# A change to a kernel

A Trainium2 kernel in raw Bass. Each change is traced through the code before it is run; then its result is given, and at the end why.

## The inputs

From the reference program:

~~~python
kernel_name = 'mk_perceiver_d2_seqx_r8_098fa1'
~~~

The reference program's inputs, by name, type and shape:

~~~text
x: float32 [2, 32, 512]
ctx_4096: float32 [2, 512, 512]
L0_xattn_Wq: float32 [512, 4096]
L0_xattn_bq: float32 [4096]
L0_xattn_Wkv: float32 [512, 2048]
L0_xattn_bkv: float32 [2048]
L0_xattn_Wo: float32 [4096, 512]
L0_xattn_bo: float32 [512]
L0_attn_w_gate: float32 [1376, 512]
L0_attn_w_up: float32 [1376, 512]
L0_attn_w_down: float32 [512, 1376]
L0_ffn_w12: float32 [1024, 512]
L0_ffn_b12: float32 [1024]
L0_ffn_w3: float32 [512, 512]
L0_ffn_b3: float32 [512]
L1_xattn_Wq: float32 [512, 4096]
L1_xattn_Wk: float32 [512, 1024]
L1_xattn_Wv: float32 [512, 1024]
L1_xattn_Wo: float32 [4096, 512]
L1_xattn_q_norm_w: float32 [128]
L1_xattn_k_norm_w: float32 [128]
L1_attn_Wq: float32 [512, 512]
L1_attn_Wk: float32 [512, 128]
L1_attn_Wv: float32 [512, 128]
L1_attn_Wo: float32 [512, 512]
L1_ffn_W: float32 [512, 512]
L1_ffn_b: float32 [512]
~~~

## The kernel

This version passes the check below. Parts that the changes do not touch are left out, as marked.

~~~python
from contextlib import ExitStack
import numpy as np
import concourse.bass as bass
from concourse import mybir
F32 = mybir.dt.float32
F32R = mybir.dt.float32r
BF16 = mybir.dt.bfloat16
U32 = mybir.dt.uint32
ALU = mybir.AluOpType
ACT = mybir.ActivationFunctionType
AX = mybir.AxisListType.X
P = 128
B, L, D = 2, 32, 512
T = B * L
S = 512
KT = D // P
NH, NKV, HD = 32, 8, 128
G = NH // NKV
NP = NKV // 2
I1 = 1376
IT = -(-I1 // P)
# ... lines 22 to 25 left out
AH, AKV, AD = 32, 8, 16
SCALE = 1.0 / float(np.sqrt(HD))
LN_EPS, RMS_EPS, BIT_EPS = 1e-5, 1e-6, 1e-5
NEG = -1e30
# ... lines 30 to 36 stand in the diff
        a = np.asarray(a)
        a = a if a.dtype == np.uint32 else np.ascontiguousarray(a, np.float32).view(np.uint32)
        full = np.zeros((P, a.shape[1]), np.uint32)
        full[:a.shape[0]] = a
        at[name] = (sum(c.shape[1] for c in cols), a.shape[1])
        cols.append(full)
    put("ident", np.eye(P))
# ... lines 44 to 47 left out
    inv = (1.0 / np.float32(10000.0) ** (np.arange(0, AD, 2, dtype=np.float32) / np.float32(AD))).astype(np.float32)
# ... lines 49 to 51 left out
    q, k = np.arange(P)[:, None] % T, np.arange(T)[None, :]
    put("mask", np.where((q // L == k // L) & (q % L >= k % L), 0.0, NEG))
# ... lines 54 to 61 stand in the diff
        out, n = [], 0
        for k in spread:
            out.append(fill[n:n + k])
            n += k
        out.append(fill[n:])
        return out
    loops = {}
    for p in range(NP):
        if p < NP - 1:
            fill = [("Q", 0, p + 1)] + [("K", 0, p + 1, i) for i in range(4)] + [("QT", 0, p + 1)]
            fill += [("V", 0, p + 1, i) for i in range(4)]
            loops[0, p] = attention(0, p, fill)
        else:
            fill = [("wg", t) for t in range(IT)] + [("wu", t) for t in range(IT)]
            loops[0, p] = attention(0, p, fill, (4, 4, 4, 3, 3))
        order += sum(loops[0, p], [])
    def context1(p):
        k, v, kt = [[(n, 1, p, i) for i in range(4)] for n in ("K", "V", "KT")]
        return [k[0], v[0], k[1], v[1], kt[0], k[2], v[2], kt[1], k[3], v[3], kt[2], kt[3]]
    order += [("x", 1)]
    search = context1(0) + [("wd", t) for t in range(IT)] + context1(1)
    search += [("w12", t) for t in range(8)] + [("w3", t) for t in range(4)]
    order += search
    order += [("sT", 0), ("sT", 1), ("x", 2), ("hT",), ("x", 3)]
    order += [("Q", 1, 0), ("LN", 1, 0), ("QT", 1, 0), ("LT", 1, 0), ("LS", 1, 0)]
    c3 = context1(3)
    extra = {0: [("bB",)] + context1(2) + [("bb",)], 1: [("bW", r) for r in range(KT)] + c3[:5], 2: c3[5:], 3: []}
    for p in range(NP):
# ... lines 90 to 96 stand in the diff
        gap = loops[1, p] = attention(1, p, fill, spread)
        for u in range(4):
            order += gap[u] + [("LP", p, u)]
        order += gap[4] + gap[5]
    order += [("x", 4), ("aQ",), ("aQT",), ("aKT",), ("aP", 0), ("aP", 1), ("aOT",), ("x", 5), ("bX",)]
    return order, loops, search
def perceiver(nc, cst, at, x, ctx_4096, L0_xattn_Wq, L0_xattn_bq, L0_xattn_Wkv, L0_xattn_bkv, L0_xattn_Wo,
# ... lines 104 to 106 left out
    order, loops, search = bank_plan()
    use = {name: i for i, name in enumerate(order)}
    WQ, WO = (L0_xattn_Wq, L1_xattn_Wq), (L0_xattn_Wo, L1_xattn_Wo)
    with ExitStack() as stack:
        def sb(name, shape, dt=F32):
            return stack.enter_context(nc.sbuf_tensor(name, shape, dt))
        def ps(name, shape=(P, 512)):
            return stack.enter_context(nc.psum_tensor(name, list(shape), F32))
        def sem(name):
            return stack.enter_context(nc.semaphore(name))
        bankA = [ps(f"bankA{i}") for i in range(NA)]
        bankS = ps("bankS", (P, 2, 512))
        bankTO = ps("bankTO", (P, 2, 512))
        bankT, bankO = bankTO[:, 0, :], bankTO[:, 1, :]
        bankW = ps("bankW")
        ncst = cst.shape[1]
        csts = sb("csts", [P, ncst])
        def const(name, rows=P):
            o, n = at[name]
            return csts[0:rows, o:o + n]
        ident, ones = const("ident"), const("ones").broadcast_to([P, P])
        ctx_hi, ctx_lo = sb("ctx_hi", [P, KT, B * S], F32R), sb("ctx_lo", [P, KT, B * S], F32R)
        wk_in, wv_in = sb("wk_in", [P, KT, 2 * HD]), sb("wv_in", [P, KT, 2 * HD])
        wk_hi, wk_lo = sb("wk_hi", [P, KT, 2 * HD], F32R), sb("wk_lo", [P, KT, 2 * HD], F32R)
        wv_hi, wv_lo = sb("wv_hi", [P, KT, 2 * HD], F32R), sb("wv_lo", [P, KT, 2 * HD], F32R)
        wq_sb = sb("wq_sb", [P, KT, 8 * HD])
        wo_sb = sb("wo_sb", [P, 8, D])
        KLEN = S + L
# ... lines 135 to 141 stand in the diff
        bqs = sb("bqs", [P, NH])
        qkw = sb("qkw", [P, 1])
        brow = sb("brow", [5, D])
        xres, xn = sb("xres", [T, D]), sb("xn", [T, D])
        xT = sb("xT", [P, KT, T])
        knat = sb("knat", [P, 2, 512])
        small = sb("small", [P, 160])
# ... lines 149 to 156 left out
        dT = late[:, 0:IT * D].rearrange("p (t n) -> p t n", t=IT)
        w3T = late[:, IT * D:(IT + 4) * D].rearrange("p (k n) -> p k n", k=KT)
        w12T = wo_sb[:, :, :].rearrange("p a n -> p (a n)").rearrange("p (k n) -> p k n", k=KT)
        ctx_in = wo_sb
        aWq = late[:, 0:KT * D].rearrange("p (k n) -> p k n", k=KT)
        aWkv = late[:, KT * D:KT * D + KT * 256].rearrange("p (k n) -> p k n", k=KT)
        aWo = late[:, 3072:3072 + KT * D].rearrange("p (k n) -> p k n", k=KT)
        bW = late[:, 5120:5120 + KT * D].rearrange("p (k n) -> p k n", k=KT)
# ... lines 165 to 167 left out
        qnat = work[:, 2368:2368 + 512]
# ... lines 169 to 173 left out
        sT = knat[:, :, :].rearrange("p a b -> p (a b)")[:, 0:IT * T].rearrange("p (t n) -> p t n", t=IT)
        o = 0
        free = {}
        for name, n in (("aqk", 384), ("akx", 256), ("aqT", 256), ("akb", 2048), ("aP", 1024), ("aPT", 1024),
                        ("avb", 256), ("rc", 384), ("rs", 384), ("by", 512), ("bx", 512), ("bxT", T * KT // 2), ("xTT", KT * P)):
            free[name] = kv[:, o:o + n]
            o += n
        aqk, akx, aqT, aP, by, bx = [free[n] for n in ("aqk", "akx", "aqT", "aP", "by", "bx")]
        akb = free["akb"].rearrange("p (j h n) -> p j h n", j=2, h=2)
        aPT = free["aPT"].rearrange("p (m t) -> p m t", m=8)
        avb = free["avb"].rearrange("p (k d) -> p k d", k=AKV)
# ... lines 185 to 192 stand in the diff
        vl = work[0:L, 4160:5184].rearrange("p (r b n) -> p r b n", r=2, b=B)
        def bias_seed(pe, dst, r, **kw):
            return pe.matmul(dst, ident[0:5, r:r + 1].broadcast_to([5, T]), brow[:, :], **kw)
        def sm(o, n=1, rows=P):
            return small[0:rows, o:o + n]
        d_cst, d_x, d_rows = sem("d_cst"), sem("d_x"), sem("d_rows")
        d_ctx = [sem(f"d_ctx{i}") for i in range(4)]
        d_wk, d_wv, d_wq, d_wo, d_late, d_out = [sem(n) for n in ("d_wk", "d_wv", "d_wq", "d_wo", "d_late", "d_out")]
        d_st = [sem(f"d_st{i}") for i in range(STG)]
        a_full = sem("a_full")
        scores_done, pt_done, o_done, w_done = [sem(n) for n in ("scores_done", "pt_done", "o_done", "w_done")]
        gate_done, up_done = sem("gate_done"), sem("up_done")
        a_free = [sem(f"a_free{i}") for i in range(NA)]
        hi_done, exp_done, pt_copied, silu_done, ss_done = [
            sem(n) for n in ("hi_done", "exp_done", "pt_copied", "silu_done", "ss_done")]
        ctx_hi_done, act_chain = sem("ctx_hi_done"), sem("act_chain")
        lo_done, rstd_done, krstd_done, pool_chain = [
            sem(n) for n in ("lo_done", "rstd_done", "krstd_done", "pool_chain")]
        negmax_done, probs_done, o_copied, x_done, xn_done, stat_done, dve_chain, w_read, exp_sum_read = [
# ... lines 212 to 219 stand in the diff
        def full(eng, name):
            eng.wait_ge(a_full, use[name] + 1)
# ... lines 222 to 226 left out
        stage_order = [n for n in order if n[0] in ("wg", "wu", "wd", "w12", "w3")]
        staged = {n: i for i, n in enumerate(stage_order)}
        def tile_rows(t):
            return min(P, I1 - t * P)
        splits = [(0, p) for p in range(NP)] + [(1, p) for p in range(NP)]
        kv_loads = [(0, p) for p in range(NP)] + [(1, 0), (1, 1), (1, 2), ("lat", 0), ("lat", 1), (1, 3),
                                                  ("lat", 2), ("lat", 3)]
        load_at = {n: i for i, n in enumerate(kv_loads)}
        def unit(layer, p, u):
            return (layer * NP + p) * 4 + u
        block = stack.enter_context(nc.Block())
        @block.sync
        def _(sp):
            def load_kv(n):
                layer, p = n
                i = load_at[n]
                if i:
                    prev = kv_loads[i - 1]
                    if prev[0] == "lat":
                        full(sp, ("LN", 1, prev[1]))
                    else:
                        sp.wait_ge(lo_done, 2 * (splits.index(prev) + 1))
                        sp.wait_ge(hi_done, 2 * (splits.index(prev) + 1))
                c = slice(2 * HD * p, 2 * HD * (p + 1))
# ... lines 251 to 253 left out
                    wk, wv = L1_xattn_Wk[:, c], L1_xattn_Wv[:, c]
                sp.dma_start(wk_in[:, :, :], wk.rearrange("(k p) n -> p k n", p=P)).then_inc(d_wk, 16)
# ... lines 256 to 262 stand in the diff
                if (layer, p) == (0, 0):
                    full(sp, ("ctx", 7))
                elif p == 0:
                    sp.wait_ge(h_done, 1)
                else:
                    sp.wait_ge(w_done, layer * (NP + 2) + p)
                sp.dma_start(wo_sb[:, :, :], WO[layer][8 * HD * p:8 * HD * (p + 1), :]
                             .rearrange("(h p) n -> p h n", p=P)).then_inc(d_wo, 16)
# ... lines 271 to 278 stand in the diff
                    dst = dst.rearrange("p (a n) -> p a n", a=4)[:, :, 0:r]
                    src = L0_attn_w_down[:, t * P:t * P + r].rearrange("(a p) n -> p a n", p=P)
# ... lines 281 to 284 left out
                sp.dma_start(dst, src).then_inc(d_st[i % STG], 16)
            for h, d in enumerate(d_ctx):
                sp.dma_start(ctx_in[:, 2 * h:2 * h + 2, :], ctx_4096[h // 2, (h % 2) * 256:(h % 2 + 1) * 256, :]
                             .rearrange("(t p) d -> p t d", p=P)).then_inc(d, 16)
            load_wq(0, 0)
# ... lines 290 to 292 left out
            load_wq(0, 1)
            load_kv((0, 2))
            load_wq(0, 2)
            load_wo(0, 1)
            load_kv((0, 3))
            load_wq(0, 3)
            for n in stage_order[:STG]:
# ... lines 300 to 306 stand in the diff
            load_kv((1, 1))
            for n in stage_order[2 * IT + STG:3 * IT + STG]:
                load_stage(n)
# ... lines 310 to 315 stand in the diff
            for dst, src in ((bW, L1_ffn_W), (aWq, L1_attn_Wq), (aWkv[:, :, 0:128], L1_attn_Wk),
                             (aWkv[:, :, 128:256], L1_attn_Wv), (aWo, L1_attn_Wo)):
                sp.dma_start(dst, src.rearrange("(k p) n -> p k n", p=P)).then_inc(d_late, 16)
            load_wq(1, 1)
            load_kv(("lat", 1))
            load_wq(1, 2)
# ... lines 322 to 324 left out
            load_wq(1, 3)
# ... lines 326 to 328 left out
            sp.wait_ge(x_done, 1)
            sp.dma_start(out.rearrange("b l d -> (b l) d"), xres[:, :]).then_inc(d_out, 16)
            sp.wait_ge(d_out, 16)
        @block.tensor
        def _(pe):
            turn = [0]
            def take(name):
                assert order[turn[0]] == name, (order[turn[0]], name)
# ... lines 337 to 341 left out
            def ctx_tile(t):
# ... lines 343 to 346 left out
                a = take(("ctx", t))
                for k in range(KT):
                    mm = pe.transpose(a[:, k * P:(k + 1) * P], ctx_in[:, t, k * P:(k + 1) * P], ident)
                mm.then_inc(a_full, 1)
            def turn_x(n, src=None):
                a = take(n)
                src = xn if src is None else src
# ... lines 354 to 360 stand in the diff
                pe.wait_ge(d_wq, 16 * (layer * NP + p + 1))
                if p == 0:
                    emptied(pe, ("x", 3 * layer))
                a = take(("Q", layer, p))
                for k in range(KT):
                    for h in range(2):
                        mm = pe.matmul(a[h * T:(h + 1) * T, :], xT[:, k, :], wq_sb[:, k, h * 512:(h + 1) * 512],
                                       start=(k == 0), stop=(k == KT - 1))
                mm.then_inc(a_full, 1)
            def turn_queries(layer, p):
                emptied(pe, ("Q", layer, p))
                a = take(("QT", layer, p))
                for g in range(G):
                    mm = pe.transpose(a[:, g * P:(g + 1) * P], qnat[:, g * P:(g + 1) * P], ident)
# ... lines 375 to 387 left out
            def keys0(p, i):
# ... lines 389 to 395 left out
                thrice(a[:, :], lambda n, k: (wk_hi, wk_lo)[n][:, k, j * HD:(j + 1) * HD],
                       lambda n, k: ctx_of(n, k, slice(b * S, (b + 1) * S))).then_inc(a_full, 1)
# ... lines 398 to 446 left out
            def weight_tile(name):
                kind, t = name
                i = staged[name]
                pe.wait_ge(d_st[i % STG], 16 * (i // STG + 1))
# ... lines 451 to 459 left out
            def general(name):
# ... lines 461 to 483 left out
                elif kind == "bb":
                    bias_seed(pe, take(name)[0:T, :], 4, start=True, stop=True).then_inc(a_full, 1)
                else:
                    weight_tile(name)
            def scores(layer, p, u):
# ... lines 489 to 502 left out
                mm = pe.matmul(bankS[:, n % 2, :], q, kT_of(slot)[:, j, b, 0:S], start=True, stop=True)
                mm.then_inc(scores_done, 1)
            def turn_probs(layer, p, u):
# ... lines 506 to 509 left out
                for k in range(4):
                    mm = pe.transpose(bankT[:, k * P:(k + 1) * P], Pr[:, n % 2, k * P:(k + 1) * P], ident)
                mm.then_inc(pt_done, 1)
                if layer:
                    a = take(("LP", p, u))
                    pe.transpose(a[0:L, 0:P], Pr[:, n % 2, S:KLEN], ident).then_inc(a_full, 1)
            def outputs(layer, p, u):
# ... lines 517 to 523 left out
                if n:
                    pe.wait_ge(o_copied, n)
                o = bankO[:, 0:P]
                c = slice(j * HD, (j + 1) * HD)
# ... lines 528 to 531 left out
                    emptied(pe, ("LP", p, u))
                    mm = pe.matmul(o, vl[:, p % 2, b, c], PTl[0:L, n % 2, :], start=False, stop=True)
                mm.then_inc(o_done, 1)
# ... lines 535 to 545 stand in the diff
                if heads[-1] == 7:
                    if p == NP - 1 and not layer:
                        mm = bias_seed(pe, bankW[0:T, :], 0, start=False, stop=True)
                    mm.then_inc(w_done, 1)
            def cross(layer, p):
# ... lines 551 to 570 left out
                if p == NP - 1:
                    wo_sum(layer, p, range(4))
                outputs(layer, p, 3)
                f(5)
                if p == NP - 1:
# ... lines 576 to 586 stand in the diff
            for i in range(4):
                by_token(("V", 0, 0, i), (wv_hi, wv_lo), 1)
            for p in range(NP):
                cross(0, p)
            turn_norm(1)
            emptied(pe, ("x", 1))
            pe.wait_ge(exp_done, 4 * NP)
            pe.wait_ge(pt_copied, 4 * NP)
            for w, dst, s, names in ((gT, bankS, gate_done, "wg"), (uT, bankTO, up_done, "wu")):
                emptied(pe, (names, IT - 2))
                emptied(pe, (names, IT - 1))
# ... lines 598 to 607 left out
            for n, ts in enumerate((range(8), range(8, IT))):
                a = take(("sT", n))
                for t in ts:
                    r = tile_rows(t)
                    mm = pe.transpose(a[0:r, (t % 8) * T:(t % 8 + 1) * T], gs[:, t * P:t * P + r], ident[0:T, 0:T])
                mm.then_inc(a_full, 1)
            emptied(pe, ("sT", 0))
# ... lines 615 to 625 stand in the diff
            emptied(pe, ("w12", 7))
            emptied(pe, ("w12", 6))
            for h in range(2):
                bias_seed(pe, bankS[h * T:(h + 1) * T, 0, :], 1 + h, start=True, stop=False)
            for k in range(KT):
                for h in range(2):
                    mm = pe.matmul(bankS[h * T:(h + 1) * T, 0, :], xT[:, k, :], w12T[:, k, h * 512:(h + 1) * 512],
                                   start=False, stop=(k == KT - 1))
            mm.then_inc(h_done, 1)
            pe.wait_ge(s_done, 2)
            turn_x(("hT",), qnat)
# ... lines 637 to 644 stand in the diff
                               start=(k == 1), stop=(k >= 2))
            mm.then_inc(w_done, 1)
            turn_norm(3)
            for name in (("Q", 1, 0), ("LN", 1, 0), ("QT", 1, 0), ("LT", 1, 0), ("LS", 1, 0)):
                general(name)
            for p in range(NP):
                cross(1, p)
            turn_norm(4)
# ... lines 653 to 657 left out
                    mm = pe.matmul(a[h * T:(h + 1) * T, 0:256], xTT[:, k, 0:T], aWq[:, k, h * 256:(h + 1) * 256],
                                   start=(k == 0), stop=(k == KT - 1))
# ... lines 660 to 665 stand in the diff
                mm = pe.transpose(a[:, j * P:(j + 1) * P], aqk[:, 0:256][:, j * P:(j + 1) * P], ident)
            mm.then_inc(a_full, 1)
            pe.wait_ge(rope_done, 2)
            a = take(("aKT",))
            for j in range(2):
                mm = pe.transpose(a[:, j * P:(j + 1) * P], akx[:, j * P:(j + 1) * P], ident)
            mm.then_inc(a_full, 1)
            emptied(pe, ("aQT",))
            emptied(pe, ("aKT",))
# ... lines 675 to 683 stand in the diff
                    mm = pe.transpose(a[:, m * P:(m + 1) * P], aP[:, n * 512 + m * P:n * 512 + (m + 1) * P], ident)
                mm.then_inc(a_full, 1)
            emptied(pe, ("aP", 0))
            emptied(pe, ("aP", 1))
            for j in range(2):
                for m in range(4):
                    for h in range(2):
                        kvh = 4 * h + 2 * j + m // 2
                        head = 16 * h + 8 * j + 2 * m
                        mm = pe.matmul(bankO[0:T, head * AD:(head + 2) * AD], aPT[:, 4 * j + m, h * T:(h + 1) * T],
                                       avb[:, kvh, :], start=True, stop=True)
            mm.then_inc(o_done, 1)
# ... lines 696 to 706 stand in the diff
            emptied(pe, ("x", 5))
            emptied(pe, ("bW", 2))
            emptied(pe, ("bW", 3))
            a = take(("bX",))
            for k in range(KT):
                mm = pe.matmul(a[0:T, :], bxT[:, k, :], bWT[:, k, :], start=(k == 0), stop=(k == KT - 1))
            mm.then_inc(a_full, 1)
        @block.scalar
        def _(act):
            def copy(name, dst, src, **kw):
                full(act, name)
                act.activation(dst, src, ACT.Copy).then_inc(empties(name), 1)
            def split_hi(layer, p):
                n = splits.index((layer, p))
                for part, (kind, src, dst, d) in enumerate((("K", wk_in, wk_hi, d_wk), ("V", wv_in, wv_hi, d_wv))):
                    act.wait_ge(d, 16 * (load_at[layer, p] + 1))
                    if n:
                        full(act, (kind,) + splits[n - 1] + (3,))
                        act.wait_ge(lo_done, 2 * n)
                    act.activation(dst[:, :, :], src[:, :, :], ACT.Copy).then_inc(hi_done, 1)
            def squares(name, rows, heads):
                m = norms.index(name)
                full(act, name)
                if m >= 4:
                    act.wait_ge(krstd_done, m - 3)
                dst = {"K": knat[:, name[-1] % 2, :], "Q": qnat, "LN": lat}[name[0]]
                if name[0] != "K" and name[2]:
                    full(act, ({"Q": "QT", "LN": "LT"}[name[0]], 1, name[2] - 1))
                for h in range(heads):
                    q = act.activation(dst[0:rows, h * HD:(h + 1) * HD], bank(name)[0:rows, h * HD:(h + 1) * HD],
                                       ACT.Square, accum_out=sm(64 + 4 * (m % 4) + h, 1, rows))
# ... lines 738 to 823 left out
            act.dma_start(xres[:, :], x.rearrange("b l d -> (b l) d")).then_inc(d_x, 16)
            r = 0
            for a, n in ((L0_xattn_bq, 32), (L0_xattn_bkv, 16), (L1_xattn_q_norm_w, 1), (L1_xattn_k_norm_w, 1)):
                act.dma_start(rows[r:r + n, :], a.rearrange("(h d) -> h d", d=HD)).then_inc(d_rows, 16)
                r += n
            r = 0
            for a in (L0_xattn_bo, L0_ffn_b12, L0_ffn_b3, L1_ffn_b):
                n = a.shape[0] // D
                act.dma_start(brow[r:r + n, :], a.rearrange("(a n) -> a n", a=n)).then_inc(d_rows, 16)
                r += n
            for t in range(8):
                full(act, ("ctx", t))
                act.activation(ctx_hi[:, :, t * P:(t + 1) * P], bank(("ctx", t))[:, :]
                               .rearrange("p (k n) -> p k n", k=KT), ACT.Copy).then_inc(ctx_hi_done, 1)
            split_hi(0, 0)
            general(("Q", 0, 0))
            for i in range(4):
                general(("K", 0, 0, i))
            for p in range(NP):
# ... lines 843 to 845 left out
            for h in range(2):
                act.activation(gs[:, h * HALF:(h + 1) * HALF].rearrange("p (c n) -> p c n", c=2),
                               bankS[h * T:(h + 1) * T, :, 0:CW], ACT.Silu).then_inc(silu_done, 1)
# ... lines 849 to 853 left out
            act.activation(qnat[0:T, :], bankS[0:T, 0, :], ACT.Silu).then_inc(silu_done, 1)
            for name in (("Q", 1, 0), ("LN", 1, 0)):
                general(name)
            for p in range(NP):
                if p == 1:
                    split_hi(1, 3)
# ... lines 860 to 865 stand in the diff
        def _(pool):
            chain = [0]
            def link(ins):
                chain[0] += 1
                ins.then_inc(pool_chain, 1)
                pool.wait_ge(pool_chain, chain[0])
            def inverse_root(dst, src, scale, eps, done):
                n = src.shape[0]
                w = src.shape[1]
                link(pool.tensor_scalar(dst, src, scale, eps, ALU.mult, ALU.add))
# ... lines 876 to 882 stand in the diff
                    pool.wait_ge(hi_done, 2 * n + part + 1)
                    pool.tensor_tensor(lo[:, :, :], src[:, :, :], hi[:, :, :].bitcast(F32), ALU.subtract)\
                        .then_inc(lo_done, 1)
            def norm(name):
# ... lines 887 to 890 left out
                rows, heads = (T, 2) if name[0] == "LN" else (P, 4)
                inverse_root(sm(80 + 4 * (m % 4), heads, rows), sm(64 + 4 * (m % 4), heads, rows), 1.0 / HD,
# ... lines 893 to 901 left out
                if name in (("V", 1, 0, 3), ("V", 1, 1, 3)):
                    split_lo(1, name[2] + 1)
            layer_norm(2)
            layer_norm(3)
            for name in norms[8:]:
                if name == ("Q", 1, 2):
                    split_lo(1, 3)
                norm(name)
# ... lines 910 to 916 stand in the diff
            def link(ins):
                chain[0] += 1
                ins.then_inc(dve_chain, 1)
                dve.wait_ge(dve_chain, chain[0])
            def copy(name, dst, src):
                full(dve, name)
# ... lines 923 to 939 stand in the diff
                a = bank(name)
                if kind == "Q" and name[1] == 1:
# ... lines 942 to 944 left out
                    if p:
                        full(dve, ("QT", 1, p - 1))
                    full(dve, name)
                    dve.tensor_tensor(qnat.rearrange("p (g d) -> p g d", g=G), a[:, :].rearrange("p (g d) -> p g d", g=G),
                                      sm(80 + 4 * (m % 4), 4).unsqueeze(2).broadcast_to([P, G, HD]), ALU.mult)\
                       .then_inc(empties(name), 1)
                elif kind == "LN":
# ... lines 952 to 954 left out
                    full(dve, name)
                    for b in range(B):
                        link(dve.tensor_copy(vl[:, p % 2, b, :], a[T + b * L:T + (b + 1) * L, 0:2 * HD]))
                    dve.tensor_tensor(lat.rearrange("p (j d) -> p j d", j=2)[0:T],
                                      a[0:T, 0:2 * HD].rearrange("p (j d) -> p j d", j=2),
                                      sm(80 + 4 * (m % 4), 2, T).unsqueeze(2).broadcast_to([T, 2, HD]), ALU.mult)\
                       .then_inc(empties(name), 1)
                elif kind == "LT":
                    p = name[2]
                    full(dve, name)
# ... lines 965 to 970 left out
                elif kind == "QT":
# ... lines 972 to 1011 left out
            def negmax(layer, p, u):
# ... lines 1013 to 1017 left out
                if not layer:
                    dve.tensor_reduce(sm(8 * r), bankS[:, r, :], AX, ALU.max, negate=True).then_inc(negmax_done, 1)
# ... lines 1020 to 1023 left out
            def probs(layer, p, u):
# ... lines 1025 to 1031 left out
                dve.tensor_scalar(Pr[:, r, 0:w], Pr[:, r, 0:w], sm(8 * r + 3), None, ALU.mult).then_inc(probs_done, 1)
            def outputs(layer, p, u):
# ... lines 1034 to 1039 left out
                src = bankO[:, 0:P].rearrange("p (g l) -> p g l", g=G)
                if layer:
                    o = dve.tensor_copy(dst, src)
                else:
                    h = 40 + 2 * p + j
                    o = dve.tensor_scalar(dst, src, colw[:, h:h + 1], None, ALU.add)
                o.then_inc(o_copied, 1)
            def cross(layer, p):
# ... lines 1048 to 1062 left out
                f(3)
                outputs(layer, p, 2)
# ... lines 1065 to 1072 stand in the diff
                full(dve, name)
# ... lines 1074 to 1086 stand in the diff
            for p in range(NP):
                cross(0, p)
            add_halves(0)
            stats()
            normalise(1)
            turned_x(1)
            dve.wait_ge(silu_done, 2)
            link(dve.scalar_tensor_tensor(out=mag, in0=gs, scalar=-1.0, in1=gs, op0=ALU.mult, op1=ALU.max))
            dve.wait_ge(up_done, 1)
            for h in range(2):
                c = slice(h * HALF, (h + 1) * HALF)
                link(dve.tensor_tensor(up[:, c].rearrange("p (c n) -> p c n", c=2),
                                       gs[:, c].rearrange("p (c n) -> p c n", c=2),
                                       bankTO[h * T:(h + 1) * T, :, 0:CW], ALU.mult))
            cand, cnt, flip, tie = sm(100, 1, T), sm(101, 1, T), sm(102, 1, T), sm(103, 1, T)
            bit, nxt = const("bit", T), const("next", T)
            link(dve.memset(cand, 2.0))
            for i in range(NBIT):
                link(dve.tensor_scalar(junk, mag, cand, 0.0, ALU.is_lt, ALU.add, accum_out=cnt))
                link(dve.tensor_scalar(flip.bitcast(U32), cnt, float(KDROP), bit[:, i:i + 1], ALU.is_ge, ALU.mult))
# ... lines 1107 to 1109 left out
            link(dve.tensor_scalar(junk, mag, cand, 0.0, ALU.is_lt, ALU.add, accum_out=cnt))
            link(dve.tensor_scalar(tie, cnt, -1.0, float(KDROP), ALU.mult, ALU.add))
            link(dve.tensor_scalar(gs, mag, cand, None, ALU.is_equal))
            link(dve.tensor_scalar(junk, mag, cand, None, ALU.is_gt))
            link(dve.tensor_tensor_scan(mag, gs, gs, 0.0, ALU.add, ALU.bypass))
            link(dve.tensor_tensor(mag, mag, gs, ALU.mult))
            link(dve.scalar_tensor_tensor(out=mag, in0=mag, scalar=tie, in1=junk, op0=ALU.is_gt, op1=ALU.max))
            dve.tensor_tensor(gs, mag, up, ALU.mult).then_inc(s_done, 1)
            for n, (a, b) in enumerate(((0, 8), (8, IT))):
# ... lines 1119 to 1122 left out
                else:
                    r = tile_rows(IT - 1)
                    link(dve.tensor_copy(sT[:, 8:IT - 1, :], src[:, 0:IT - 9, :]))
                    dve.tensor_copy(sT[0:r, IT - 1, :], src[0:r, IT - 9, :]).then_inc(empties(("sT", 1)), 1)
# ... lines 1127 to 1131 left out
            dve.tensor_tensor(qnat[0:T, :], qnat[0:T, :], bankS[T:P, 0, :], ALU.mult).then_inc(s_done, 1)
# ... lines 1133 to 1140 left out
            dve.tensor_reduce(sm(60), bW[:, :, :].rearrange("p k n -> p (k n)"), AX, ALU.add,
                              apply_absolute_value=True).then_inc(b_w, 1)
# ... lines 1143 to 1154 left out
            heads = a[:, 0:384].rearrange("p (h s d) -> p h s d", s=2, d=AD // 2)
            for s in range(2):
                for dst, c in ((rc, cos), (rs, sin)):
                    link(dve.tensor_tensor(dst[:, :, s, :], heads[:, :, s, :],
                                           c.unsqueeze(1).broadcast_to([P, 24, AD // 2]), ALU.mult))
            qk = aqk[:, :].rearrange("p (h s d) -> p h s d", s=2, d=AD // 2)
            link(dve.tensor_tensor(qk[:, :, 0, :], rc[:, :, 0, :], rs[:, :, 1, :], ALU.subtract))
            dve.tensor_tensor(qk[:, :, 1, :], rc[:, :, 1, :], rs[:, :, 0, :], ALU.add).then_inc(rope_done, 1)
            dve.wait_ge(rope_done, 1)
            for h in range(2):
                r = slice(h * T, (h + 1) * T)
                src = aqk[r, 256 + h * 64:256 + (h + 1) * 64].rearrange("p (k d) -> p k d", d=AD)
                e = dve.tensor_copy(akx[r, :].rearrange("p (k g d) -> p k g d", k=4, g=G),
                                    src.unsqueeze(2).broadcast_to([T, 4, G, AD]))
                if h == 0:
                    link(e)
            e.then_inc(rope_done, 1)
            v = a[:, 384:512].rearrange("p (k d) -> p k d", d=AD)
            link(dve.tensor_copy(avb[0:T, :, 0:AD], v[0:T]))
            dve.tensor_copy(avb[T:P, :, AD:2 * AD], v[T:P]).then_inc(empties(("aQ",)), 1)
            copy(("aQT",), aqT[:, :], bank(("aQT",))[:, 0:256])
            full(dve, ("aKT",))
            for j in range(2):
                for h in range(2):
                    src = bank(("aKT",))[:, j * P + h * T:j * P + (h + 1) * T]
                    e = dve.tensor_tensor(akb[:, j, h, :].rearrange("p (g k) -> p g k", g=8),
                                          src.unsqueeze(1).broadcast_to([P, 8, T]),
                                          const("block").unsqueeze(2).broadcast_to([P, 8, T]), ALU.mult)
                    if (j, h) != (1, 1):
                        link(e)
            e.then_inc(empties(("aKT",)), 1)
            dve.wait_ge(scores_done, 8 * NP + 1)
# ... lines 1187 to 1219 stand in the diff
            full(dve, ("bX",))
            dve.scalar_tensor_tensor(out=by[0:T, :], in0=bank(("bX",))[0:T, :], scalar=sm(42, 1, T),
                                     in1=b_bias[0:T, :], op0=ALU.mult, op1=ALU.add).then_inc(b_g, 1)
            link(dve.tensor_tensor(xn[:, :], xn[:, :], xres[:, :], ALU.add))
            dve.wait_ge(b_g, 2)
            dve.tensor_tensor(xres[:, :], xn[:, :], by[0:T, :], ALU.add).then_inc(x_done, 1)
# ... lines 1226 to 1229 left out
def kernel(**inputs):
# ... lines 1231 to 1233 left out
    table, at = shape_constants()
# ... lines 1235 to 1241 left out
    out = nc.dram_tensor("out", (B, L, D), F32, kind="ExternalOutput").ap()
    perceiver(nc, cst, at, *args, out)
    return run(nc, [arrays], core_ids=[0]).results[0]["out"]
~~~

## The check

Each version is built for the chip and then run in the instruction-level simulator with its race detector on. The run must end, and the outputs must be finite and agree with the reference within bounds. A version can fail by a data race, a semaphore race, a deadlock, NaN or inf, wrong values, a read of memory that it has not written, or a refusal by the build. The simulator fills memory that was never written with NaN and refuses most reads of bytes that still belong to an earlier tile.

## Change 1, to the kernel above

~~~diff
--- before.py
+++ after.py
@@ -30,7 +30,7 @@
 ROUND = 12582912.0
 NBIT = 31
 NA = 3
-STG = 3
+STG = 8
 def shape_constants():
     cols, at = [], {}
     def put(name, a):
@@ -54,8 +54,7 @@
     put("block", np.kron(np.eye(8), np.ones((AD, 1))))
     return np.concatenate(cols, 1), at
 def bank_plan():
-    order = [("ctx", t) for t in range(8)] + [("rows",), ("x", 0)]
-    order += [("Q", 0, 0), ("QT", 0, 0)]
+    order = [("ctx", t) for t in range(8)] + [("x", 0), ("Q", 0, 0), ("rows",), ("QT", 0, 0)]
     order += [("K", 0, 0, i) for i in range(4)] + [("V", 0, 0, i) for i in range(4)]
     gaps = (2, 2, 2, 1, 1)
     def attention(layer, p, fill, spread=gaps):
@@ -90,7 +89,8 @@
         fill = extra[p]
         if p < NP - 1:
             n = 5
-            fill = fill[:2] + [("Q", 1, p + 1), ("LN", 1, p + 1)] + fill[2:n] + [("QT", 1, p + 1), ("LT", 1, p + 1)] \
+            k = 5 if p == 1 else 2
+            fill = fill[:k] + [("Q", 1, p + 1), ("LN", 1, p + 1)] + fill[k:n] + [("QT", 1, p + 1), ("LT", 1, p + 1)] \
                 + fill[n:]
             fill += [("LS", 1, p + 1)]
         spread = (3, 3, 3, 2, 2) if p == 0 else (3, 3, 2, 2, 1)
@@ -135,7 +135,8 @@
         PAIR = 4 * KLEN + 8 * 2 * HD
         kv = sb("kv", [P, 3 * PAIR])
         late = sb("late", [P, IT * D + 4 * D])
-        stage = sb("stage", [P, STG, D])
+        stage = wq_sb[:, :, :].rearrange("p k n -> p (k n)").rearrange("p (s n) -> p s n", s=STG)
+        bitw = sb("bitw", [P, 3, D])
         work = sb("work", [P, 5184])
         rows = sb("rows", [P, P])
         colw = sb("colw", [P, 64])
@@ -185,8 +186,8 @@
         rc, rs = [free[n].rearrange("p (h s d) -> p h s d", s=2, d=AD // 2) for n in ("rc", "rs")]
         xTT = free["xTT"].rearrange("p (k t) -> p k t", k=KT)
         cos, sin = const("cos"), const("sin")
-        b_bias = stage[:, 0, :]
-        bWT = stage[:, 1:3, :].rearrange("p a n -> p (a n)").bitcast(BF16).rearrange("p (k n) -> p k n", k=KT)
+        b_bias = bitw[:, 0, :]
+        bWT = bitw[:, 1:3, :].rearrange("p a n -> p (a n)").bitcast(BF16).rearrange("p (k n) -> p k n", k=KT)
         bxT = free["bxT"].bitcast(BF16).rearrange("p (k n) -> p k n", k=KT)
         lsc = rows
         norms = [n for n in order if n[:2] in (("K", 1), ("Q", 1), ("LN", 1))]
@@ -212,8 +213,8 @@
             sem(n) for n in ("negmax_done", "probs_done", "o_copied", "x_done", "xn_done", "stat_done",
                              "dve_chain", "w_read", "exp_sum_read")]
         s_done, h_done, gu_read = sem("s_done"), sem("h_done"), sem("gu_read")
-        rope_done, causal_max_done, causal_exp_done, causal_probs_done = [
-            sem(n) for n in ("rope_done", "causal_max_done", "causal_exp_done", "causal_probs_done")]
+        rope_done, causal_max_done, causal_exp_done = [
+            sem(n) for n in ("rope_done", "causal_max_done", "causal_exp_done")]
         b_w, b_x, b_g = [sem(n) for n in ("b_w", "b_x", "b_g")]
         def bank(name):
             return bankA[use[name] % NA]
@@ -256,7 +257,7 @@
                 sp.dma_start(wv_in[:, :, :], wv.rearrange("(k p) n -> p k n", p=P)).then_inc(d_wv, 16)
             def load_wq(layer, p):
                 if (layer, p) != (0, 0):
-                    full(sp, ("Q", layer, p - 1) if p else ("Q", 0, NP - 1))
+                    full(sp, ("Q", layer, p - 1) if p else stage_order[-1])
                 sp.dma_start(wq_sb[:, :, :], WQ[layer][:, 8 * HD * p:8 * HD * (p + 1)]
                              .rearrange("(k p) n -> p k n", p=P)).then_inc(d_wq, 16)
             def load_wo(layer, p):
@@ -271,8 +272,7 @@
             def load_stage(n):
                 i = staged[n]
                 kind, t = n
-                if i >= STG:
-                    full(sp, stage_order[i - STG])
+                full(sp, stage_order[i - STG] if i >= STG else ("Q", 0, NP - 1))
                 dst = stage[:, i % STG, :]
                 if kind == "wd":
                     r = tile_rows(t)
@@ -300,7 +300,6 @@
                 load_stage(n)
             load_wo(0, 2)
             load_kv((1, 0))
-            load_wq(1, 0)
             load_wo(0, 3)
             for n in stage_order[STG:2 * IT + STG]:
                 load_stage(n)
@@ -310,6 +309,7 @@
             load_kv((1, 2))
             for n in stage_order[3 * IT + STG:]:
                 load_stage(n)
+            load_wq(1, 0)
             load_kv(("lat", 0))
             load_wo(1, 0)
             sp.wait_ge(w_done, NP + 2)
@@ -354,7 +354,15 @@
                 for k in range(KT):
                     mm = pe.transpose(a[:, k * T:(k + 1) * T], src[0:T, k * P:(k + 1) * P], ident[0:T, 0:T])
                 mm.then_inc(a_full, 1)
+            def seed_stream(n):
+                if n:
+                    pe.wait_ge(w_read, n)
+                else:
+                    pe.wait_ge(d_x, 16)
+                pe.matmul(bankW[0:T, :], ident[0:T, 0:T], xres[:, :], start=True, stop=False)
             def turn_norm(layer):
+                if layer < 5:
+                    seed_stream(layer)
                 pe.wait_ge(xn_done, layer + 1)
                 turn_x(("x", layer))
             def queries(layer, p):
@@ -535,11 +543,9 @@
             def wo_sum(layer, p, heads):
                 pe.wait_ge(o_copied, unit(layer, p, 1 if heads[-1] < G else 3) + 1)
                 pe.wait_ge(d_wo, 16 * (layer * NP + p + 1))
-                if p == 0 and layer:
-                    pe.wait_ge(w_read, 3)
                 for h in heads:
                     half = h % 2
-                    first = p == 0 and h < 2
+                    first = p == 0 and h == 1
                     last = p == NP - 1 and h >= 6 and not (half == 0 and not layer)
                     mm = pe.matmul(bankW[half * T:(half + 1) * T, :], oT[:, h, :], wo_sb[:, h, :],
                                    start=first, stop=last)
@@ -576,11 +582,11 @@
                     wo_sum(layer, p, range(4, 8))
             for t in range(8):
                 ctx_tile(t)
+            turn_norm(0)
+            queries(0, 0)
             pe.wait_ge(d_rows, 128)
             a = take(("rows",))
             pe.transpose(a[:, 0:50], rows[0:50, :], ident[0:50, 0:50]).then_inc(a_full, 1)
-            turn_norm(0)
-            queries(0, 0)
             turn_queries(0, 0)
             for i in range(4):
                 keys0(0, i)
@@ -615,11 +621,10 @@
             emptied(pe, ("sT", 1))
             emptied(pe, ("wd", IT - 2))
             emptied(pe, ("wd", IT - 1))
-            pe.wait_ge(w_read, 1)
             for t in range(IT):
                 r, half = tile_rows(t), t % 2
                 mm = pe.matmul(bankW[half * T:(half + 1) * T, :], sT[0:r, t, :], dT[0:r, t, :],
-                               start=(t < 2), stop=(t >= IT - 2))
+                               start=(t == 1), stop=(t >= IT - 2))
             mm.then_inc(w_done, 1)
             turn_norm(2)
             emptied(pe, ("x", 2))
@@ -637,8 +642,7 @@
             emptied(pe, ("hT",))
             emptied(pe, ("w3", 2))
             emptied(pe, ("w3", 3))
-            pe.wait_ge(w_read, 2)
-            bias_seed(pe, bankW[0:T, :], 3, start=True, stop=False)
+            bias_seed(pe, bankW[0:T, :], 3, start=False, stop=False)
             for k in range(KT):
                 half = k % 2
                 mm = pe.matmul(bankW[half * T:(half + 1) * T, :], xT[:, k, :], w3T[:, k, :],
@@ -660,6 +664,9 @@
             for k in range(KT):
                 mm = pe.matmul(a[:, 256:512], xTT[:, k, :], aWkv[:, k, :], start=(k == 0), stop=(k == KT - 1))
             mm.then_inc(a_full, 1)
+            for j in range(2):
+                pe.matmul(bankS[:, j, :], ident, const("mask").unsqueeze(1).broadcast_to([P, 8, T]),
+                          start=True, stop=False, skip_group_check=True)
             pe.wait_ge(rope_done, 1)
             a = take(("aQT",))
             for j in range(2):
@@ -675,9 +682,9 @@
             for j in range(2):
                 for h in range(2):
                     mm = pe.matmul(bankS[h * T:(h + 1) * T, j, :], aqT[:, j * P + h * T:j * P + (h + 1) * T],
-                                   akb[:, j, h, :], start=True, stop=True)
+                                   akb[:, j, h, :], start=False, stop=True, skip_group_check=True)
             mm.then_inc(scores_done, 1)
-            pe.wait_ge(causal_probs_done, 1)
+            pe.wait_ge(causal_exp_done, 1)
             for n in range(2):
                 a = take(("aP", n))
                 for m in range(4):
@@ -696,11 +703,10 @@
             pe.wait_ge(o_copied, 8 * NP + 1)
             turn_x(("aOT",), qnat)
             emptied(pe, ("aOT",))
-            pe.wait_ge(w_read, 4)
             for k in range(KT):
                 half = k % 2
                 mm = pe.matmul(bankW[half * T:(half + 1) * T, :], xT[:, k, :], aWo[:, k, :],
-                               start=(k < 2), stop=(k >= 2))
+                               start=(k == 1), stop=(k >= 2))
             mm.then_inc(w_done, 1)
             pe.wait_ge(xn_done, 6)
             turn_x(("x", 5), bx)
@@ -860,6 +866,8 @@
                 cross(1, p)
             act.wait_ge(causal_max_done, 1)
             act.activation(aP[:, :], aP[:, :], ACT.Exp, scale=float(AD) ** -0.5).then_inc(causal_exp_done, 1)
+            copy(("aP", 0), aPT[:, 0:4, :], bank(("aP", 0))[:, :].rearrange("p (m t) -> p m t", m=4))
+            act.activation(sm(46), sm(48), ACT.Gelu)
             act.wait_ge(b_g, 1)
             act.activation(by[0:T, :], by[0:T, :], ACT.Gelu).then_inc(b_g, 1)
         @block.gpsimd
@@ -876,7 +884,7 @@
                 pool.tensor_tensor(dst, dst, sm(48, w, n), ALU.pow).then_inc(done, 1)
             def layer_norm(layer):
                 pool.wait_ge(stat_done, layer + 1)
-                inverse_root(sm(34, 1, T), sm(33, 1, T), 1.0, LN_EPS, rstd_done)
+                pool.tensor_tensor(sm(35, 1, T), sm(34, 1, T), sm(48, 1, T), ALU.pow).then_inc(rstd_done, 1)
             def split_lo(layer, p):
                 n = splits.index((layer, p))
                 for part, (src, hi, lo, d) in enumerate(((wk_in, wk_hi, wk_lo, d_wk), (wv_in, wv_hi, wv_lo, d_wv))):
@@ -910,7 +918,7 @@
             layer_norm(4)
             layer_norm(5)
             pool.wait_ge(b_x, 1)
-            inverse_root(sm(36, 1, T), sm(35, 1, T), 1.0 / D, BIT_EPS, b_x)
+            inverse_root(sm(36, 1, T), sm(43, 1, T), 1.0 / D, BIT_EPS, b_x)
         @block.vector
         def _(dve):
             chain = [0]
@@ -923,17 +931,17 @@
                 dve.tensor_copy(dst, src).then_inc(empties(name), 1)
             def stats():
                 link(dve.bn_stats(sm(20, 6, T), xres[:, :]))
-                dve.bn_aggr(sm(32, 2, T), sm(20, 6, T)).then_inc(stat_done, 1)
+                link(dve.bn_aggr(sm(32, 2, T), sm(20, 6, T)))
+                dve.tensor_scalar(sm(34, 1, T), sm(33, 1, T), LN_EPS, None, ALU.add).then_inc(stat_done, 1)
             def normalise(layer):
                 dve.wait_ge(rstd_done, layer + 1)
-                dve.tensor_scalar(xn[:, :], xres[:, :], sm(32, 1, T), sm(34, 1, T), ALU.subtract, ALU.mult)\
+                dve.tensor_scalar(xn[:, :], xres[:, :], sm(32, 1, T), sm(35, 1, T), ALU.subtract, ALU.mult)\
                    .then_inc(xn_done, 1)
             def turned_x(layer):
                 copy(("x", layer), xT[:, :, :], bank(("x", layer))[:, 0:KT * T].rearrange("p (k n) -> p k n", k=KT))
             def add_halves(n):
                 dve.wait_ge(w_done, (4, 5, 6, 10, 11)[n])
-                link(dve.tensor_tensor(xres[:, :], xres[:, :], bankW[0:T, :], ALU.add))
-                dve.tensor_tensor(xres[:, :], xres[:, :], bankW[T:P, :], ALU.add).then_inc(w_read, 1)
+                dve.tensor_tensor(xres[:, :], bankW[0:T, :], bankW[T:P, :], ALU.add).then_inc(w_read, 1)
                 dve.wait_ge(w_read, n + 1)
             def general(name):
                 kind = name[0]
@@ -1065,8 +1073,6 @@
                 f(4)
                 outputs(layer, p, 3)
                 f(5)
-            dve.wait_ge(d_x, 16)
-            stats()
             for t in range(8):
                 name = ("ctx", t)
                 dve.wait_ge(ctx_hi_done, t + 1)
@@ -1074,13 +1080,16 @@
                 c = slice(t * P, (t + 1) * P)
                 dve.tensor_tensor(ctx_lo[:, :, c], bank(name)[:, :].rearrange("p (k n) -> p k n", k=KT),
                                   ctx_hi[:, :, c].bitcast(F32), ALU.subtract).then_inc(empties(name), 1)
+                if t == 5:
+                    dve.wait_ge(d_x, 16)
+                    stats()
             normalise(0)
+            turned_x(0)
             copy(("rows",), colw[:, 0:50], bank(("rows",))[:, 0:50])
             emptied(dve, ("rows",))
             link(dve.tensor_scalar(bqs[:, :], colw[:, 0:NH], SCALE, None, ALU.mult))
             link(dve.scalar_tensor_tensor(out=qkw[:, :], in0=colw[:, 48:49], scalar=SCALE, in1=colw[:, 49:50],
                                           op0=ALU.mult, op1=ALU.mult))
-            turned_x(0)
             general(("QT", 0, 0))
             for i in range(4):
                 general(("V", 0, 0, i))
@@ -1187,33 +1196,37 @@
             sc = bankS[:, :, :].rearrange("p j (g k) -> p (j g) k", k=T)
             pr = aP[:, :].rearrange("p (h k) -> p h k", k=T)
             wide = lambda v: v.unsqueeze(2).broadcast_to([P, 16, T])
-            link(dve.tensor_tensor(pr, sc, const("mask").unsqueeze(1).broadcast_to([P, 16, T]), ALU.add))
-            link(dve.tensor_reduce(sm(112, 16), pr, AX, ALU.max))
-            dve.tensor_tensor(pr, pr, wide(sm(112, 16)), ALU.subtract).then_inc(causal_max_done, 1)
+            link(dve.tensor_reduce(sm(112, 16), sc, AX, ALU.max))
+            dve.tensor_tensor(pr, sc, wide(sm(112, 16)), ALU.subtract).then_inc(causal_max_done, 1)
             dve.wait_ge(causal_exp_done, 1)
             link(dve.tensor_reduce(sm(128, 16), pr, AX, ALU.add))
             link(dve.reciprocal(sm(144, 16), sm(128, 16)))
-            dve.tensor_tensor(pr, pr, wide(sm(144, 16)), ALU.mult).then_inc(causal_probs_done, 1)
-            for n in range(2):
-                copy(("aP", n), aPT[:, 4 * n:4 * n + 4, :], bank(("aP", n))[:, :].rearrange("p (m t) -> p m t", m=4))
+            copy(("aP", 1), aPT[:, 4:8, :], bank(("aP", 1))[:, :].rearrange("p (m t) -> p m t", m=4))
             dve.wait_ge(o_done, 8 * NP + 1)
-            dve.tensor_copy(qnat[0:T, :], bankO[0:T, :]).then_inc(o_copied, 1)
+            for h in range(2):
+                c = slice(h * 256, (h + 1) * 256)
+                o = dve.tensor_tensor(qnat[0:T, c].rearrange("p (h d) -> p h d", d=AD),
+                                      bankO[0:T, c].rearrange("p (h d) -> p h d", d=AD),
+                                      small[h * T:(h + 1) * T, 144:160].unsqueeze(2).broadcast_to([T, 16, AD]),
+                                      ALU.mult)
+                if h == 0:
+                    link(o)
+            o.then_inc(o_copied, 1)
             copy(("aOT",), xT[:, :, :], bank(("aOT",))[:, 0:KT * T].rearrange("p (k n) -> p k n", k=KT))
             add_halves(4)
             stats()
             dve.wait_ge(rstd_done, 6)
-            link(dve.tensor_scalar(xn[:, :], xres[:, :], sm(32, 1, T), sm(34, 1, T), ALU.subtract, ALU.mult))
-            dve.tensor_tensor_reduce(by[0:T, :], xn[:, :], xn[:, :], 1.0, 0.0, ALU.mult, ALU.add, sm(35, 1, T))\
+            link(dve.tensor_scalar(xn[:, :], xres[:, :], sm(32, 1, T), sm(35, 1, T), ALU.subtract, ALU.mult))
+            dve.tensor_tensor_reduce(by[0:T, :], xn[:, :], xn[:, :], 1.0, 0.0, ALU.mult, ALU.add, sm(43, 1, T))\
                .then_inc(b_x, 1)
+            link(dve.tensor_reduce(sm(37, 1, T), xn[:, :], AX, ALU.max, apply_absolute_value=True))
             dve.wait_ge(b_x, 2)
-            link(dve.tensor_scalar(bx[0:T, :], xn[:, :], sm(36, 1, T), None, ALU.mult))
-            link(dve.tensor_reduce(sm(37, 1, T), bx[0:T, :], AX, ALU.max, apply_absolute_value=True))
-            link(dve.tensor_scalar(sm(38, 1, T), sm(37, 1, T), BIT_EPS, None, ALU.max))
+            link(dve.tensor_scalar(sm(38, 1, T), sm(37, 1, T), sm(36, 1, T), BIT_EPS, ALU.mult, ALU.max))
             link(dve.reciprocal(sm(39, 1, T), sm(38, 1, T)))
             link(dve.tensor_scalar(sm(40, 1, T), sm(39, 1, T), 127.0, None, ALU.mult))
-            link(dve.tensor_scalar(bx[0:T, :], bx[0:T, :], sm(40, 1, T), ROUND, ALU.mult, ALU.add))
-            link(dve.tensor_scalar(bx[0:T, :], bx[0:T, :], ROUND, 127.0, ALU.subtract, ALU.min))
-            dve.tensor_scalar(bx[0:T, :], bx[0:T, :], -128.0, None, ALU.max).then_inc(xn_done, 1)
+            link(dve.tensor_scalar(bx[0:T, :], xn[:, :], sm(36, 1, T), sm(40, 1, T), ALU.mult, ALU.mult))
+            link(dve.tensor_scalar(bx[0:T, :], bx[0:T, :], ROUND, ROUND, ALU.add, ALU.subtract))
+            dve.tensor_scalar(bx[0:T, :], bx[0:T, :], 127.0, -128.0, ALU.min, ALU.max).then_inc(xn_done, 1)
             copy(("x", 5), bxT[:, :, :], bank(("x", 5))[:, 0:KT * T].rearrange("p (k n) -> p k n", k=KT))
             link(dve.reciprocal(sm(41, 1, T), sm(40, 1, T)))
             link(dve.tensor_tensor(sm(42, 1, T), sm(41, 1, T), sm(63, 1, T), ALU.mult))
~~~

### Trace

1. Hunks in order.
 - `STG` 3 to 8. `bank_plan` moves `("rows",)` behind `("Q",0,0)`. Layer-1 `fill` uses `k = 5 if p == 1 else 2`.
 - `stage` becomes a view of `wq_sb`; `bitw` is new and holds `b_bias`, `bWT`. `causal_probs_done` goes.
 - `load_wq` and `load_stage` wait on other `full` names; `load_wq(1, 0)` moves later.
 - `seed_stream` puts `xres` into `bankW[0:T]`; `start` flags change and `w_read` waits move.
 - The mask is seeded into `bankS`; the scores accumulate on it.
 - `aP` copies split between ScalarE and VectorE; a Gelu on `sm(46)` is added; normalisation moves behind the output matmul.
 - LayerNorm scalars move to `sm(34)`, `sm(35)`, `sm(43)`; `add_halves` becomes one add; the quantising tail is shortened.

2. Does `stage` fit and stay clear of the query weights? `wq_sb` is [128, 4, 1024], so 4096 columns = 8 × 512. Stages 0..7 wait for `full(("Q",0,3))`, so the last layer-0 query matmul has read `wq_sb`. Stage i waits for stage i-8, and `load_wq(1, 0)` waits for `stage_order[-1]`, item 44 of 45. `d_st[i % 8]` reaches 16·(i//8+1) in single steps. `bitw` takes the 6144 bytes per partition that `stage` had. No overlap arises.

3. Does the sync queue stall? Stages 0..7 now block until `("Q",0,3)`, first in the `p = 2` fill. Stages 8..29 wait for at most stage 21, the last `wu`. `load_kv((1,1))` follows; stages 30..40 wait for at most 32, the last `wd`, before `context1(1)` ends. No cycle on these printed lines.

4. Reordered start. Indices: `x` 8 (bank 2), `Q` 9 (bank 0), `rows` 10 (bank 1), `QT` 11 (bank 2). TensorE takes them in that order, and VectorE empties `x` before `rows`. At `t == 5` VectorE also waits for `d_x`. The order agrees with the assert in `take`.

5. Seeded residual. `seed_stream(n)` waits `w_read >= n`, and `add_halves(n-1)` brings it there. The seed sets bits on partitions 0..63; the `start=True` of half 1 clears partitions 64..127. The Trainium skill's PSUM page makes the zero region bank × quadrants written, so the seed keeps its bits.

6. `add_halves` now reads `bankW[0:T, :]` and `bankW[T:P, :]`, both in PSUM. The PSUM page of the Trainium skill allows a VectorE instruction one tensor input from PSUM; with two, the second is read as zeros and no error is reported. On that statement half 1 would be lost. Whether the build refuses it or the simulator adds both halves is not in the printed lines. This stays an open suspicion of wrong values or refusal.

7. The `k = 5` fill. `extra[1]` is `bW 0..3` followed by `c3[:5]`, and `c3[0]` is `("K",1,3,0)`. Before, `fill[:2]` gave bW0, bW1, Q(1,2), LN(1,2), bW2, bW3, K(1,3,0). Now `fill[:5]` gives bW0..bW3, K(1,3,0), and only then Q(1,2), LN(1,2), QT, LT. So K(1,3,0) moves ahead of Q(1,2) in `order`, and in `norms`, which is filtered from `order`.

8. Does anything depend on that order? GpSimd runs `for name in norms[8:]: if name == ("Q", 1, 2): split_lo(1, 3)` and then `norm(name)`. The first eight norms are the K tiles of contexts 0 and 1, so K(1,3,0) is inside this loop. It now comes before the Q(1,2) trip, so GpSimd enters `norm(("K",1,3,0))` with `split_lo(1, 3)` still ahead of it.

9. What does that norm need? It takes the root of `sm(64 + 4*(m % 4))`, which ScalarE's `squares` writes after `full(act, name)`, that is after TensorE has produced K(1,3,0). That product uses the pair 3 weights in `wk_hi` and `wk_lo`, and `wk_lo` for pair 3 is written only by `split_lo(1, 3)`. The norm's own wait and the layer-1 K matmul's `lo_done` wait are in left-out lines. The data flow needs both, and the `ss_done` and `lo_done` semaphores exist for them.

10. Could another engine do the split? `split_hi(1, 3)` on ScalarE at `p == 1` writes only the high parts. The other visible calls, at `("V",1,0,3)` and `("V",1,1,3)`, give pairs 1 and 2. So TensorE waits for `lo_done` of pair 3, ScalarE for K(1,3,0), and GpSimd for ScalarE, with the split behind it in its own queue. The ring closes on every schedule.

11. Remaining places. The mask rhs has 8·64 = 512 columns, and `bankS` readers are done through the `xn_done` chain. Reciprocals `sm(144,16)` at row h·64+t, entry 8j+g, match head 16h+8j+g; `in0` is PSUM and `in1` SBUF, so the quadrant rule on two SBUF inputs does not apply. `sm(35)` is rewritten only after `stat_done`, and `sm(43)` replaces the old `sm(35)` in both places. `sm(46)` is read nowhere in the printed lines.

12. Weighing. The ring of steps 7 to 10 is met during layer 1, `p = 1`, whatever the timing. The two-PSUM add of step 6 breaks a rule of the chip, but its effect in the check is uncertain; wrong values could only be seen if the run ended. Unless the build refuses that add first, the run should stall with GpSimd waiting in the norm of K(1,3,0).

Verdict before the run: it deadlocks (chance of passing: 8 in 100).

### Result

The version was refused by the build.

~~~text
AssertionError: tensor_tensor: in0 and in1 cannot both be in PSUM; an instruction reads at most one non-scalar input from PSUM (copy one to SBUF first)
  line 1256, in kernel: perceiver(nc, cst, at, *args, out)
  line 922, in perceiver: @block.vector
  line 1098, in _: add_halves(0)
  line 944, in add_halves: dve.tensor_tensor(xres[:, :], bankW[0:T, :], bankW[T:P, :], ALU.add).then_inc(w_read, 1)
~~~

## Trying a fix

Step 6 found it: `add_halves(0)`, line 944, gives `tensor_tensor` both `bankW` halves as `in0` and `in1`. One half must pass through SBUF; `xres` is free for it. The ring of steps 7 to 10 is cured by splitting pair 3 before `("K", 1, 3, 0)`.

~~~diff
--- before.py
+++ after.py
@@ -913,5 +913,5 @@
             layer_norm(3)
             for name in norms[8:]:
-                if name == ("Q", 1, 2):
+                if name == ("K", 1, 3, 0):
                     split_lo(1, 3)
                 norm(name)
@@ -942,5 +942,6 @@
             def add_halves(n):
                 dve.wait_ge(w_done, (4, 5, 6, 10, 11)[n])
-                dve.tensor_tensor(xres[:, :], bankW[0:T, :], bankW[T:P, :], ALU.add).then_inc(w_read, 1)
+                link(dve.tensor_copy(xres[:, :], bankW[0:T, :]))
+                dve.tensor_tensor(xres[:, :], xres[:, :], bankW[T:P, :], ALU.add).then_inc(w_read, 1)
                 dve.wait_ge(w_read, n + 1)
             def general(name):
~~~

Each add now has one PSUM input, and `link` orders the copy before it; `w_done` follows the seed's read of `xres`. The split needs `split_hi(1, 3)`, which ScalarE issues before `cross(1, 1)`, and no longer stands behind the norm it feeds. Remaining risks are a left-out wait tied to the old order, the mask accumulation in `bankS`, and the fused rounding with `ROUND`. A pass is more likely than not. Chance of passing: 77 in 100.

The patched version passed the check.

The run confirms that the build accepts the copy and the add and that every compared value agrees; the patched version was not run on a chip. The patch cures the refusal and keeps the seed, giving up the single-instruction add. "One half must pass through SBUF" is too strong: both products could also accumulate in one PSUM half. The moved `split_lo(1, 3)` was not tested alone, and its ring rests partly on left-out waits.

## Why change 1 failed

The rule that decides is the builder's assertion, the same limit as on the Trainium skill's PSUM page. Before the change each add took `xres` from SBUF and one half of `bankW`. The ring has its own rule: in an in-order queue, the split that feeds a product must stand ahead of any wait for that product's result. Before the change `("Q", 1, 2)` came before `("K", 1, 3, 0)`, so the split stood ahead of that norm.

On a chip. The build refuses this version, so no program exists and nothing reaches a chip.

The trace in hindsight. Step 6 found the line and the limit, then left it as "an open suspicion of wrong values or refusal", and step 12 ranked it below the ring, so the verdict named a deadlock that no run could reach. Two things were on the page: each version is built before it is run, and a refusal by the build is a failure. A forbidden operand in the change's own line should therefore have outranked a stall that needs a run.

Steps 7 to 10 describe a second fault. No run shows it, since the build stopped first. The patched version keeps the reordered `fill` and moves `split_lo(1, 3)` ahead of the norm of K(1,3,0). Its pass agrees with the trace's reading but does not prove it, because the reordered `fill` was not run with the split left where it was.

Step 1 counts `sm(43)` among the LayerNorm scalars; it holds the sum of squares of `xn` that GpSimd scales by `1.0 / D`. This does not bear on the refusal.

To carry over. When a change gives a VectorE instruction two tensor inputs, check where both live: at most one may be in PSUM, and pointer scalars do not count. An illegal operand that a build check can refuse comes before any fault that needs a run.
